# A change to a kernel

A Trainium2 kernel in raw Bass. Each change is traced through the code before it is run; then its result is given, and at the end why.

## The inputs

The reference program's inputs, by name, type and shape:

~~~text
L0_attn_x: float32 [4, 512, 128]
L0_attn_ln_g: float32 [128]
L0_attn_ln_b: float32 [128]
L0_attn_mh_g: float32 [8, 64]
L0_attn_mh_b: float32 [8, 64]
L0_attn_W_up_l: float32 [256, 128]
L0_attn_b_up_l: float32 [256]
L0_attn_W_up_r: float32 [512, 128]
L0_attn_b_up_r: float32 [512]
L0_attn_W_down: float32 [128, 512]
L0_attn_b_down: float32 [128]
L0_attn_conv_w: float32 [4]
L0_attn_conv_b: float32 []
L0_attn_W_skip: float32 [512, 256]
L0_attn_b_skip: float32 [512]
L0_attn_W_i: float32 [8, 256]
L0_attn_b_i: float32 [8]
L0_attn_W_f: float32 [8, 256]
L0_attn_b_f: float32 [8]
L0_attn_W_o: float32 [512, 256]
L0_attn_b_o: float32 [512]
L0_attn_W_q: float32 [512, 256]
L0_attn_b_q: float32 [512]
L0_attn_W_k: float32 [512, 256]
L0_attn_b_k: float32 [512]
L0_attn_W_v: float32 [512, 256]
L0_attn_b_v: float32 [512]
L0_ffn_w_router: float32 [128, 8]
L0_ffn_w1: float32 [8, 128, 512]
L0_ffn_b1: float32 [8, 512]
L0_ffn_w2: float32 [8, 512, 128]
L0_ffn_b2: float32 [8, 128]
~~~

## The kernel

This version passes the check below. Parts that the changes do not touch are left out, as marked.

~~~python
import math
from contextlib import ExitStack
import concourse.bass as bass
from concourse import mybir
F32 = mybir.dt.float32
F32R = mybir.dt.float32r
BF16 = mybir.dt.bfloat16
I32 = mybir.dt.int32
U32 = mybir.dt.uint32
ALU = mybir.AluOpType
ACT = mybir.ActivationFunctionType
AX_X = mybir.AxisListType.X
P = 128
D = 128
NT = 16
NB = 4
NC = 4
S = NC * P
NE = 8
F = 512
FC = F // P
NBLK = NT + NE - 1
W1C = F + FC
SLOT = D + 1
RING = 4
H = 8
HD = 64
HID = H * HD
# ... lines 29 to 34 stand in the diff
CAP = 15.0
NEG = -1.0e30
CONST = {}
# ... lines 38 to 51 left out
class Steps:
    def __init__(self, eng, sem):
        self.eng, self.sem, self.base, self.n = eng, sem, 0, 0
    def did(self, ins):
        ins.then_inc(self.sem, 1)
        self.n += 1
    def do(self, ins):
        self.did(ins)
        self.eng.wait_ge(self.sem, self.base + self.n)
    def settle(self):
        self.eng.wait_ge(self.sem, self.base + self.n)
    def loop(self, i, per):
        self.before = self.base + self.n
# ... lines 65 to 68 left out
def macaron(nc, x, consts, colpack, rowpack, w_router, w1, w2, b2, wul, wult, wurt, wqt, wkt, wskt, wvt, wot,
# ... lines 70 to 72 left out
    NFILL = -(-NSLOT // FROWS)
# ... lines 74 to 76 left out
    with ExitStack() as ctx:
        def sb(name, shape, dt=F32):
            return ctx.enter_context(nc.sbuf_tensor(name, shape, dt))
        def sem(name):
            return ctx.enter_context(nc.semaphore(name))
        bank = [ctx.enter_context(nc.psum_tensor(f"bank{i}", [P, 512], F32)) for i in range(8)]
        with ExitStack() as first:
            def whole(name, shape):
                return first.enter_context(nc.sbuf_tensor(name, shape, F32))
# ... lines 86 to 93 left out
        with ExitStack() as second:
            second.enter_context(nc.sbuf_tensor("BEFORE_XN1", [P, NE * FC * D + 4 * HID], F32))
# ... lines 96 to 109 left out
        WR, WRC = sb("WR", [P, NE]), sb("WRC", [P, NE])
# ... lines 111 to 126 left out
        def const(name):
            a, w = CONST[name]
            return K[:, a:a + w]
        def row(name, w):
            if name in BROW:
                return BROWS[:, BROW[name]:BROW[name] + w]
            return ROWS[:, ROW[name]:ROW[name] + w]
# ... lines 134 to 138 left out
        XNT = sb("XNT", [P, 4, 512])
        ST = sb("ST", [P, NT, 6])
        LNA = sb("LNA", [P, 8, NT])
        EX = sb("EX", [P, NT, NE])
        OH = sb("OH", [P, NT, NE])
        RT = sb("RT", [P, 8, NT])
# ... lines 145 to 150 left out
        EIDF = sb("EIDF", [P, 24])
        EID, ROWNO = sb("EID", [P, 24], I32), sb("ROWNO", [P, 24], I32)
        FILL1 = sb("FILL1", [P, FROWS, SLOT])
        TRIB, ONESB, OHB = sb("TRIB", [P, P], BF16), sb("ONESB", [P, P], BF16), sb("OHB", [P, 4, NE], BF16)
        CT = sb("CT", [P, 16, NE])
        ROWF = sb("ROWF", [P, 24])
        POS = sb("POS", [P, NT], U32)
        MHALF = sb("MHALF", [P, NT])
# ... lines 159 to 162 left out
        HT = sb("HT", [P, 2, FC, P])
# ... lines 164 to 204 left out
        SK = [HT[:, i, :, :].rearrange("p c t -> p (c t)") for i in range(2)] + [SK23[:, i, :] for i in range(2)]
# ... lines 206 to 208 left out
        H2 = w1r_flat[:, 0:HID].rearrange("p (h d) -> p h d", h=H)
# ... lines 210 to 212 left out
        HS = sb("HS", [P, 4, H])
# ... lines 214 to 219 left out
        ffn_loaded, folds_loaded, attn_loaded = sem("ffn_loaded"), sem("folds_loaded"), sem("attn_loaded")
        router_sum, router_ready = sem("router_sum"), sem("router_ready")
        cleared, constants_cast = sem("cleared"), sem("constants_cast")
        counted, picks_ready = sem("counted"), sem("picks_ready")
        bif_scaled, bif_full, carry_ready = sem("bif_scaled"), sem("bif_full"), sem("carry_ready")
        fill_made, out_stored = sem("fill_made"), sem("out_stored")
        slots_filled = [sem(f"slots_filled_{f}") for f in range(2)]
        dve_step, pool_step = sem("dve_step"), sem("pool_step")
        def per_ffn(name):
            return [sem(f"{name}_{f}") for f in range(2)]
        def per_ffn_ring(name, n=RING):
            return [[sem(f"{name}_{f}_{i}") for i in range(n)] for f in range(2)]
        var_ready, rstd_ready, xn_ready = per_ffn("var_ready"), per_ffn("rstd_ready"), per_ffn("xn_ready")
        shift_ready = per_ffn("shift_ready")
# ... lines 234 to 240 stand in the diff
        h_full, relu_act, relu_dve = per_ffn("h_full"), per_ffn("relu_act"), per_ffn("relu_dve")
        y_full, y_ready, y_sent = per_ffn("y_full"), per_ffn("y_ready"), per_ffn_ring("y_sent")
        y_loaded, ffn_done = per_ffn_ring("y_loaded"), per_ffn("ffn_done")
        folds_ready, fold_full, folds_split = sem("folds_ready"), sem("fold_full"), sem("folds_split")
        skip_bias_ready = sem("skip_bias_ready")
        attn_consts = sem("attn_consts")
        w2_loaded, w_high, w_low = sem("w2_loaded"), sem("w_high"), sem("w_low")
        xt_high, xc_high, xc_low = sem("xt_high"), sem("xc_high"), sem("xc_low")
        a_var, a_rstd, z_ready, u_ready = sem("a_var"), sem("a_rstd"), sem("z_ready"), sem("u_ready")
        ubd_ready = sem("ubd_ready")
        pj_full, pj_free = sem("pj_full"), [sem(f"pj_free_{i}") for i in range(2)]
        tr_full, tr_free = sem("tr_full"), sem("tr_free")
        tanh_ready, xc_ready, rows_ready = sem("tanh_ready"), sem("xc_ready"), sem("rows_ready")
        rth_ready, m3_ready = sem("rth_ready"), sem("m3_ready")
        dm_full, dm_free, st_full, pt_ready = sem("dm_full"), sem("dm_free"), sem("st_full"), sem("pt_ready")
        hv_full, hv_read, cs_ready, qs_ready = sem("hv_full"), sem("hv_read"), sem("cs_ready"), sem("qs_ready")
        cen_ready, sq_ready, hvar_ready = sem("cen_ready"), sem("sq_ready"), sem("hvar_ready")
        hn_ready, outg_ready = sem("hn_ready"), sem("outg_ready")
        PJ = bank[0:2]
# ... lines 260 to 278 stand in the diff
            return dm_full, b * NDM + DM_USES.index(use) + 1
        def dm_read_at(b, use):
# ... lines 281 to 283 left out
        def tr_read_at(b, use):
            return tr_free, tr_at(b, use) + 1
# ... lines 286 to 294 stand in the diff
            for j in range(NBLK % RING):
                turn(NBLK // RING * RING + j, j, NBLK // RING)
        GROUPS = [[(0, NT // 2), (NT // 2, NT)], [(0, NT - 4), (NT - 4, NT)]]
        TAIL = NBLK // RING * RING
        @block.sync
        def _(sp):
            for q in range(4):
                sp.dma_start(X[:, 4 * q:4 * q + 4, :], x_v[:, 4 * q:4 * q + 4, :]).then_inc(x_loaded[q], 16)
            sp.wait_ge(fill_made, 1)
            sp.dma_start(slots[0].rearrange("(p k) w -> p k w", p=P), FILL).then_inc(slots_filled[0], 16)
            sp.dma_start(COLS[:, :], colpack).then_inc(cols_loaded, 16)
            sp.dma_start(BROWS[0:1, :], rowpack[0:NBROW].unsqueeze(0)).then_inc(cols_loaded, 16)
            sp.dma_start(ROWS[:, :], rowpack[NBROW:NBROW + NROW].partition_broadcast(P)).then_inc(cols_loaded, 16)
            sp.dma_start(K[:, FIRST:], consts[:, FIRST:KEPT]).then_inc(consts_loaded, 16)
            sp.dma_start(W1[:, :, :], w1).then_inc(ffn_loaded, 16)
            sp.dma_start(W2[:, :, :, :], w2).then_inc(ffn_loaded, 16)
            sp.dma_start(B2[:, :, :], b2.partition_broadcast(P)).then_inc(ffn_loaded, 16)
            for f in range(2):
                if f == 1:
# ... lines 314 to 326 stand in the diff
                        return
# ... lines 328 to 342 stand in the diff
                for k in range(TAIL - RING, NBLK):
                    turn(k, k % RING, k // RING)
                for j in range(RING):
                    sp.wait_ge(y_sent[f][j], 16 * len(range(j, NBLK, RING)))
# ... lines 347 to 349 left out
            for g in range(4):
                sp.wait_ge(ffn_done[1], 4 * g + 4)
                sp.dma_start(out_v[:, 4 * g:4 * g + 4, :], X[:, 4 * g:4 * g + 4, :]).then_inc(out_stored, 16)
            sp.wait_ge(out_stored, 64)
        @block.gpsimd
        def _(pool):
            g = nc.gpsimd
            step = Steps(pool, pool_step)
# ... lines 358 to 373 left out
            def rstd(f, group):
                lo, hi = GROUPS[f][group]
                pool.wait_ge(var_ready[f], group + 1)
                g.tensor_tensor(LNA[:, 5, lo:hi], LNA[:, 4, lo:hi], MHALF[:, lo:hi], ALU.pow).then_inc(rstd_ready[f], 1)
            def token_numbers(f):
                step.do(g.tensor_copy(XN[f][:, :, D], const("token")))
            def scatter(f, lo, hi, done):
                for t in range(lo, hi):
                    g.indirect_dma_start(out=slots[f], out_offset=bass.IndirectOffsetOnAxis(ap=POS[:, t:t + 1], axis=0),
                                         in_=XN[f][:, t, :], in_offset=None).then_inc(done, 16)
            def ffn(f):
                if f == 0:
                    pool.wait_ge(first_loaded, 32)
                    g.tensor_copy(FILL[:, :, D], const("fill")).then_inc(fill_made, 1)
# ... lines 388 to 392 left out
                    pool.wait_ge(slots_filled[0], 16)
                    pool.wait_ge(pos_ready[0], 1)
# ... lines 395 to 408 stand in the diff
                for k in range(NBLK):
                    j = k % RING
# ... lines 411 to 414 left out
            def norms(b):
                pool.wait_ge(a_var, b + 1)
                g.tensor_tensor(LA[:, 6:8, :], LA[:, 4:6, :], MHALF[:, 0:8].rearrange("p (i j) -> p i j", i=2),
                                ALU.pow).then_inc(a_rstd, 1)
            def add_bdown(b):
# ... lines 420 to 425 stand in the diff
                step.do(g.tensor_tensor(HS[:, 3, :], HS[:, 2, :], MHALF[:, 0:H], ALU.pow))
                step.do(g.tensor_tensor(H2[:, :, :], H2[:, :, :],
                                        HS[:, 3, :].unsqueeze(2).to_broadcast([P, H, HD]), ALU.mult))
                step.do(g.tensor_tensor(H2[:, :, :], H2[:, :, :],
                                        row("mhg", HID).rearrange("p (h d) -> p h d", h=H), ALU.mult))
                pool.wait_ge(*pj_read_at(b, f"s{c}"))
                g.tensor_tensor(H2[:, :, :].rearrange("p h d -> p (h d)"), H2[:, :, :].rearrange("p h d -> p (h d)"),
                                SK[c], ALU.add).then_inc(hn_ready, 1)
            def sequence(b, last):
# ... lines 435 to 438 left out
                head_norm(b, 0)
                head_norm(b, 1)
# ... lines 441 to 447 stand in the diff
            add_bdown(0)
            with pool.Fori(0, NB - 1) as b:
# ... lines 450 to 455 left out
        def _(act):
# ... lines 457 to 459 left out
            for dst, src in ((WULT[:, :], wult), (WURT[:, :], wurt), (WVT[:, :, :], wvt), (WOT[:, :, :], wot),
# ... lines 461 to 482 stand in the diff
                    act.wait_ge(consts_loaded, 16)
                    a.activation(IDB[:, :], ident, ACT.Copy)
# ... lines 485 to 488 left out
                    a.activation(SELQ[:, :, :].rearrange("p c (h s) -> p (c h) s", h=H),
                                 PICK[:, :, :].rearrange("p c h -> p (c h)").unsqueeze(2).to_broadcast([P, NC * H, P]),
                                 ACT.Copy).then_inc(constants_cast, 1)
# ... lines 492 to 506 left out
                def turn(k, j, n):
                    if not (isinstance(k, int) and k + 2 >= NBLK):
                        x_block(k + 2, (j + 2) % RING)
                    if not (isinstance(k, int) and k + 1 >= NBLK):
                        relu(k + 1, (j + 1) % RING)
                x_block(0, 0)
# ... lines 513 to 518 stand in the diff
            def head_silu(b):
                act.wait_ge(xc_ready, b + 1)
                for j in range(2):
                    act.wait_ge(*pj_full_at(b, f"x{j}"))
                    i = pj_bank(f"x{j}")
                    a.activation(YH[:, j, :], PJ[i][:, :], ACT.Identity, scale=0.5, bias=HBX[:, j:j + 1])\
                     .then_inc(pj_free[i], 1)
                act.wait_ge(*pj_read_at(b, "x0"))
                act.wait_ge(*pj_read_at(b, "x1"))
# ... lines 528 to 537 left out
            def head_qk(b, m):
                use = f"q{m}" if m < 4 else f"k{m - 4}"
# ... lines 540 to 578 left out
            def squares(b, c):
                act.wait_ge(cen_ready, b * NC + c + 1)
                a.activation(SQ[:, :, :], H2[:, :, :], ACT.Square).then_inc(sq_ready, 1)
            def out_t(b, c):
                act.wait_ge(*tr_full_at(b, f"o{c}"))
                a.activation(OUTT[:, :, :].rearrange("p m t -> p (m t)"), TR[:, :], ACT.Copy, scale=0.5)\
                    .then_inc(tr_free, 1)
            def chunk(b, c, last):
                nxt = (b, c + 1) if c < NC - 1 else None if last else (b + 1, 0)
                if c:
# ... lines 589 to 603 stand in the diff
                if c == NC - 1 and not last:
# ... lines 605 to 607 left out
                    take(*nxt, "r")
# ... lines 609 to 616 stand in the diff
            def sequence(b, last):
                for c in range(NC):
                    chunk(b, c, last)
# ... lines 620 to 630 stand in the diff
                    head_columns(b + 1)
                    decays(b + 1, 0, 0)
                out_t(b, 3)
            def split_weights():
                act.wait_ge(y_full[0], NBLK)
                act.wait_ge(attn_consts, 1)
                act.wait_ge(attn_loaded, 64)
                for high, weights, scale in ((WQH, WQT, 1.0), (WKH, WKT, HD ** -0.5), (WSKH, WSKT, 1.0)):
                    a.activation(high[:, :, :], weights[:, :, :], ACT.Copy, scale=scale).then_inc(w_high, 1)
# ... lines 640 to 658 left out
        def _(pe):
            t_ = nc.tensor
            def mm(o, l, r, start=True, stop=True):
                return t_.matmul(o, l, r, start=start, stop=stop, skip_group_check=True)
            def mm3(o, l, r, start=True, stop=True):
                mm(o, l[0], r[0], start, False)
                mm(o, l[0], r[1], False, False)
                return mm(o, l[1], r[0], False, stop)
            def xn_channels(f, q):
# ... lines 668 to 704 stand in the diff
                n = NT - EARLY
                oh = OHB[:, :, :].rearrange("p t e -> p (t e)")
# ... lines 707 to 711 left out
                ins.then_inc(ranks_full[1], 1)
            def ffn(f):
# ... lines 714 to 723 left out
                else:
                    pe.wait_ge(onehot_ready[f], 1)
                    oh = OH[:, :, :].rearrange("p t e -> p (t e)")
# ... lines 727 to 772 left out
                def turn(k, j, n):
# ... lines 774 to 776 left out
                    if not (isinstance(k, int) and k + 1 >= NBLK):
                        up(k + 1, (j + 1) % RING)
                    down(k, j, e)
# ... lines 780 to 788 stand in the diff
                pe.wait_ge(dm_free, b * NDM + DM_USES.index(use) + 1)
                return DM
            def tr_wait(b, use):
                pe.wait_ge(tr_free, tr_at(b, use))
                return TR
            def head_z(b):
                pe.wait_ge(z_ready, b + 1)
                dst = pj_wait(b, "z")
# ... lines 797 to 799 left out
            def head_x(b):
                pe.wait_ge(*pj_read_at(b, "z"))
                for j in range(2):
                    at = slice(j * P, (j + 1) * P)
                    mm3(pj_wait(b, f"x{j}")[:, :], (WCH[:, at], WCL[:, at]), (XTH[:, :], XTL[:, :]))\
                        .then_inc(pj_full, 1)
            def head_gates(b):
                pe.wait_ge(xc_ready, b + 2)
                dst = pj_wait(b, "gates")
# ... lines 809 to 818 left out
            def head_qk(b, high, low, name, between=None):
                if name == "q":
                    pe.wait_ge(xc_low, b + 1)
                for m in range(4):
                    if m == 1 and between:
                        between()
                    dst = pj_wait(b, f"{name}{m}")
                    for j in range(2):
                        at = slice(m * P, (m + 1) * P)
# ... lines 828 to 830 left out
            def head_columns(b):
                pe.wait_ge(rows_ready, b + 1)
                dst = dm_wait(b, "columns")
# ... lines 834 to 837 left out
            def k_tokens(b, c):
                dst = tr_wait(b, f"k{c}")
# ... lines 840 to 842 left out
            def project(b, c, what):
                at = slice(c * P, (c + 1) * P)
# ... lines 845 to 849 left out
                dst = pj_wait(b, f"{what}{c}")
# ... lines 851 to 890 left out
            def to_state(b, c):
                pe.wait_ge(*pj_read_at(b, f"v{c}"))
                pe.wait_ge(*tr_read_at(b, f"k{c}"))
                dst = tr_wait(b, f"u{c}")
# ... lines 895 to 906 left out
            def transpose_out(b, c):
                pe.wait_ge(outg_ready, b * NC + c + 2)
                dst = tr_wait(b, f"o{c}")
# ... lines 910 to 912 left out
            def down_out(b, c):
                dst = tr_wait(b, f"d{c}")
# ... lines 915 to 917 left out
            def chunk(b, c, last):
# ... lines 919 to 923 left out
                else:
# ... lines 925 to 952 stand in the diff
                if more:
# ... lines 954 to 967 stand in the diff
                head_columns(b)
# ... lines 969 to 1003 left out
        def _(dve):
            v = nc.vector
            step = Steps(dve, dve_step)
            do, did = step.do, step.did
            def bc(ap, shape):
                return ap.unsqueeze(len(ap.shape)).to_broadcast(shape)
# ... lines 1010 to 1024 left out
            def layer_moments(f, group):
                lo, hi = GROUPS[f][group]
# ... lines 1027 to 1037 left out
            def shift(f, group):
                lo, hi = GROUPS[f][group]
                dve.wait_ge(rstd_ready[f], group + 1)
                v.scalar_tensor_tensor(out=LNA[:, 6, lo:hi], in0=LNA[:, 0, lo:hi], scalar=-1.0, in1=LNA[:, 5, lo:hi],
                                       op0=ALU.mult, op1=ALU.mult).then_inc(shift_ready[f], 1)
            def ffn(f):
                if f == 0:
                    dve.wait_ge(first_loaded, 32)
                    router()
                    layer_moments(0, 0)
# ... lines 1048 to 1069 stand in the diff
                do(v.tensor_tensor(OH[:, lo:hi, :], OH[:, lo:hi, :], rev, ALU.mult))
# ... lines 1071 to 1088 stand in the diff
                                        TOTE[:, :, :].rearrange("p e t -> p (e t)"), 0.0, ALU.mult, ALU.add))
                do(v.tensor_copy(CT[:, 1, :], INCL[:, :, EARLY - 1]))
                do(v.tensor_tensor(INCL[:, :, :], INCL[:, :, :], TOTE[:, :, :], ALU.subtract))
                do(v.tensor_tensor(INCL[:, :, :], INCL[:, :, :], bc(CT[:, 0, :], [P, NE, NT]), ALU.add))
                do(v.tensor_tensor(RK[:, 0:EARLY, :], EARLY_RANKS[:, 0:n].rearrange("p (t e) -> p t e", e=NE),
                                   INCL[:, :, 0:EARLY].rearrange("p e t -> p t e"), ALU.add))
# ... lines 1095 to 1101 stand in the diff
                do(v.tensor_reduce(CT[:, 2, :], CMP[:, :, :], AX_X, ALU.add))
                do(v.tensor_scalar(CT[:, 2, :], CT[:, 2, :], -1.0, None, ALU.add))
                do(v.tensor_tensor_scan(CT[:, 3, :], const("ones")[:, 0:NE], CT[:, 2, :], 0.0, ALU.mult, ALU.add))
                did(v.tensor_tensor(CT[:, 4, :], CT[:, 2, :], CT[:, 3, :], ALU.subtract))
                did(v.tensor_scalar(CT[:, 9, :], CT[:, 2, :], -1.0, float(REGION), ALU.mult, ALU.add))
                step.settle()
# ... lines 1108 to 1113 stand in the diff
                did(v.tensor_reduce(EIDF[:, at:at + n], BE[:, 0:n, :], AX_X, ALU.add))
                step.settle()
                do(v.tensor_tensor(BE[:, 0:n, :], BE[:, 0:n, :],
                                   CT[:, 9, :].unsqueeze(1).to_broadcast([P, n, NE]), ALU.mult))
                do(v.tensor_reduce(ROWF[:, at:at + n], BE[:, 0:n, :], AX_X, ALU.add))
                do(v.tensor_tensor(ROWF[:, at:at + n], ROWF[:, at:at + n], const("blk")[:, 0:n], ALU.add))
# ... lines 1120 to 1137 stand in the diff
                did(v.tensor_tensor(CT[:, 7, :], CT[:, 6, :], CT[:, 4, :], ALU.subtract))
                did(v.tensor_scalar(CT[:, 9, :], CT[:, 6, :], -1.0, float(REGION), ALU.mult, ALU.add))
                step.settle()
# ... lines 1141 to 1156 stand in the diff
                do(v.tensor_copy(TOTE[:, :, :], bank[2][:, P:2 * P].rearrange("p (t e) -> p e t", e=NE)))
                do(v.tensor_tensor_scan(INCL[:, :, :].rearrange("p e t -> p (e t)"), const("reset16"),
                                        TOTE[:, :, :].rearrange("p e t -> p (e t)"), 0.0, ALU.mult, ALU.add))
                do(v.tensor_tensor(CMP[:, :, :], bc(INCL[:, :, NT - 1], [P, NE, NT]),
                                   const("thr").unsqueeze(1).to_broadcast([P, NE, NT]), ALU.is_gt))
                did(v.tensor_tensor(INCL[:, :, :], INCL[:, :, :], TOTE[:, :, :], ALU.subtract))
                do(v.tensor_reduce(EB[:, 0, :], CMP[:, :, :], AX_X, ALU.add))
                do(v.tensor_tensor_scan(EB[:, 1, :], const("ones")[:, 0:NE], EB[:, 0, :], 0.0, ALU.mult, ALU.add))
                do(v.tensor_tensor(EB[:, 2, :], EB[:, 1, :], EB[:, 0, :], ALU.subtract))
                do(v.scalar_tensor_tensor(out=INCL[:, :, :], in0=bc(EB[:, 2, :], [P, NE, NT]), scalar=float(P),
                                          in1=INCL[:, :, :], op0=ALU.mult, op1=ALU.add))
                do(v.tensor_tensor(RK[:, :, :], bank[2][:, 0:P].rearrange("p (t e) -> p t e", e=NE),
                                   INCL[:, :, :].rearrange("p e t -> p t e"), ALU.add))
# ... lines 1170 to 1176 stand in the diff
                do(v.tensor_reduce(EIDF[:, :], BE[:, :, :], AX_X, ALU.add))
                do(v.tensor_scalar(EIDF[:, :], EIDF[:, :], float(NE - 1), None, ALU.min))
                v.tensor_copy(EID[:, :], EIDF[:, :]).then_inc(eid_ready[f], 1)
                dve.wait_ge(eid_ready[f], 1)
            def blocks(f):
                def copy_idx(k, j):
# ... lines 1183 to 1187 left out
                    else:
                        at = CONST["fill"][0]
# ... lines 1190 to 1207 left out
                def turn(k, j, n):
# ... lines 1209 to 1216 left out
                copy_w1(0, 0)
                copy_w1(1, 1)
# ... lines 1219 to 1227 stand in the diff
                    scale_norm(0)
                    combine(0, 1)
# ... lines 1230 to 1270 left out
            def attn_setup():
# ... lines 1272 to 1274 left out
                do(v.tensor_scalar(TZ[0:1, :], const("ones")[0:1, :], col("g", 0, 0, 1), -1.0, ALU.mult, ALU.mult))
# ... lines 1276 to 1302 left out
                did(v.tensor_copy(ONESR[:, :], const("ones")[0:65, :]))
# ... lines 1304 to 1367 left out
                do(v.tensor_tensor_scan(FL[:, 0, :], const("ones"), F15[:, :], 0.0, ALU.mult, ALU.add))
# ... lines 1369 to 1422 left out
            def centre(b, c):
# ... lines 1424 to 1435 left out
                dve.wait_ge(hv_read, n + 2)
                dve.wait_ge(*pj_read_at(b, f"o{c}"))
                flat = H2[:, :, :].rearrange("p h d -> p (h d)")
# ... lines 1439 to 1443 left out
                 .then_inc(cen_ready, 1)
            def variance(b, c):
# ... lines 1446 to 1451 stand in the diff
                if c:
                    dve.wait_ge(*tr_full_at(b, f"o{c - 1}"))
# ... lines 1454 to 1459 left out
            def chunk(b, c, last):
                more = c < NC - 1
                if c:
                    weigh(b, c, 0)
                else:
                    take_k(b, 0)
                if c >= 2:
                    update_x(b, c - 2)
                if c:
                    variance(b, c - 1)
                if more:
                    take_k(b, c + 1)
# ... lines 1472 to 1478 stand in the diff
                    take_r(b + 1, 0)
                if more:
                    take_r(b, c + 1)
                if last and c == 0:
# ... lines 1483 to 1488 stand in the diff
                    new_state(b, c)
# ... lines 1490 to 1498 left out
            def sequence(b, last):
                for c in range(NC):
                    chunk(b, c, last)
                if not last:
# ... lines 1503 to 1517 stand in the diff
            reset_state()
# ... lines 1519 to 1532 left out
def _shape_constants(np):
    k = np.zeros((P, NCONST), np.float32)
    def put(name, a):
        at, w = CONST[name]
# ... lines 1537 to 1594 left out
~~~

## The check

Each version is built for the chip and then run in the instruction-level simulator with its race detector on. The run must end, and the outputs must be finite and agree with the reference within bounds. A version can fail by a data race, a semaphore race, a deadlock, NaN or inf, wrong values, a read of memory that it has not written, or a refusal by the build. The simulator fills memory that was never written with NaN and refuses most reads of bytes that still belong to an earlier tile. The race detector takes semaphore waits and drains, with what follows from them, as order. Queue order serves between TensorE's matmuls and transposes, except in the row-tile case below; on another engine it does not order a compute instruction's write after an earlier compute instruction's read, whatever the distance. It also counts as data races, when nothing orders them, two engines on one PSUM bank and 32-partition quadrant, reads included; two matmuls from different row tiles of one tiling mode into one bank and quadrant; and two Pool instructions in which different Q7 cores both read or both write the same 16 partitions, the cores being counted from each operand's start partition. A wait on an engine's compute instruction covers its earlier compute instructions. Most reads of SBUF or PSUM bytes last written under another tensor's name are refused, padding included.

## Change 1, to the kernel above

~~~diff
--- before.py
+++ after.py
@@ -29,6 +29,7 @@
 NP_ = H // 2
 EARLY = NT - 4
 AHEAD = 5
+AMID = 4
 REGION = NT
 NSLOT = NE * REGION + NBLK - AHEAD
 FROWS = 4
@@ -234,7 +235,7 @@
         xt_full, xt_copied, logits_full = per_ffn("xt_full"), per_ffn("xt_copied"), per_ffn("logits_full")
         shifted, exp_ready, onehot_ready = per_ffn("shifted"), per_ffn("exp_ready"), per_ffn("onehot_ready")
         ranks_full, pos_ready, scattered = per_ffn("ranks_full"), per_ffn("pos_ready"), per_ffn("scattered")
-        scattered_early = sem("scattered_early")
+        scattered_early, last_rstd = sem("scattered_early"), sem("last_rstd")
         eid_ready, xb_loaded = per_ffn("eid_ready"), per_ffn_ring("xb_loaded")
         xbt_full, xbt_copied, w1_copied = per_ffn("xbt_full"), per_ffn("xbt_copied"), per_ffn("w1_copied")
         idx_copied = per_ffn("idx_copied")
@@ -260,19 +261,22 @@
         TR, DM = bank[2], bank[3]
         SB = bank[4:6]
         NB_ = bank[6:8]
-        EARLY_LOGITS, EARLY_RANKS = bank[1], bank[0]
-        LATE_LOGITS, LATE_RANKS = bank[0][:, 0:NT * NE], bank[0][:, 2 * P:3 * P]
+        EARLY_LOGITS, EARLY_RANKS = PJ[1], PJ[0]
+        LATE_LOGITS, LATE_RANKS = bank[6], bank[7]
         PJ_USES = ["z", "x0", "x1", "v0", "o0", "gates", "r0", "q0", "q1", "q2", "q3", "k0", "k1", "k2", "k3", "s0",
                    *(f"{what}{c}" for c in range(1, NC) for what in "vors")]
         NPJ = len(PJ_USES)
+        LAST_USES = [*PJ_USES[:20], "xt0", "xt1", *PJ_USES[20:24], "xt2", "lg", *PJ_USES[24:28], "rk"]
+        def pj_uses(b):
+            return LAST_USES if isinstance(b, int) and b == NB - 1 else PJ_USES
         TR_USES = ["k0", "k1", "u0", "k2", "u1", "o0", "d0", "k3", "u2", "o1", "d1", "o2", "d2", "o3", "d3"]
         NTR = len(TR_USES)
         def pj_bank(use):
-            return PJ_USES.index(use) % 2
+            return LAST_USES.index(use) % 2
         def pj_full_at(b, use):
-            return pj_full, b * NPJ + PJ_USES.index(use) + 1
+            return pj_full, b * NPJ + pj_uses(b).index(use) + 1
         def pj_read_at(b, use):
-            return pj_free[pj_bank(use)], b * (NPJ // 2) + PJ_USES.index(use) // 2 + 2
+            return pj_free[pj_bank(use)], b * (NPJ // 2) + pj_uses(b).index(use) // 2 + 2
         DM_USES = ["carry", "columns", *(f"{what}{c}" for c in range(NC) for what in ("even", "odd", "state"))]
         NDM = len(DM_USES)
         def dm_full_at(b, use):
@@ -286,9 +290,11 @@
         def tr_full_at(b, use):
             return tr_full, tr_at(b, use)
         block = ctx.enter_context(nc.Block())
-        def over_blocks(eng, turn):
+        def over_blocks(eng, turn, between=None):
             for j in range(RING):
                 turn(j, j, 0)
+            if between:
+                between()
             with eng.Fori(1, NBLK // RING) as n:
                 for j in range(RING):
                     turn(RING * n + j, j, n)
@@ -314,13 +320,13 @@
                     for i in range(NFILL):
                         rows = slots[1][i * FROWS * P:(i + 1) * FROWS * P, :]
                         sp.dma_start(rows.rearrange("(p k) w -> p k w", p=P), FILL1[:, :, :]).then_inc(slots_filled[1], 16)
-                    sp.wait_ge(pj_full, NB * NPJ)
+                    sp.wait_ge(*pj_full_at(NB - 1, "s3"))
                     sp.dma_start(W2[:, :, :, :], w2).then_inc(w2_loaded, 16)
-                def load_block(k, j):
+                def row_of(k):
                     if f == 1:
-                        row = sp.value_load(ROWNO[0:1, bass.ds(k, 1)], min_val=0, max_val=(NSLOT - 1) * P)
-                    else:
-                        row = k * P
+                        return sp.value_load(ROWNO[0:1, bass.ds(k, 1)], min_val=0, max_val=(NSLOT - 1) * P)
+                    return k * P
+                def load_block(k, j, row):
                     sp.dma_start(XB[:, j, :], slots[f][bass.ds(row, P), :]).then_inc(xb_loaded[f][j], 16)
                 def turn(k, j, n):
                     if isinstance(k, int) and k + RING >= NBLK:
@@ -328,15 +334,18 @@
                     sp.wait_ge(xbt_full[f], k + 1)
                     sp.wait_ge(idx_copied[f], k + 1)
                     if f == 1 and j == AHEAD - RING:
+                        sp.wait_ge(eid_ready[f], 2)
                         sp.wait_ge(scattered[f], 16 * (NT - EARLY))
-                    load_block(k + RING, j)
+                    load_block(k + RING, j, row_of(k + RING))
                 if f == 0:
                     sp.wait_ge(scattered[f], 16 * NT)
                 else:
                     sp.wait_ge(eid_ready[f], 1)
+                first = [row_of(j) for j in range(RING)]
+                if f == 1:
                     sp.wait_ge(scattered_early, 16 * EARLY)
                 for j in range(RING):
-                    load_block(j, j)
+                    load_block(j, j, first[j])
                 with sp.Fori(0, TAIL // RING - 1) as n:
                     for j in range(RING):
                         turn(RING * n + j, j, n)
@@ -395,14 +404,7 @@
                     pool.wait_ge(xn_ready[0], NT)
                     scatter(0, 0, NT, scattered[0])
                 else:
-                    pool.wait_ge(pj_full, NB * NPJ)
-                    token_numbers(1)
-                    pool.wait_ge(slots_filled[1], 16 * NFILL)
-                    pool.wait_ge(pos_ready[1], 1)
-                    pool.wait_ge(xn_ready[1], EARLY)
-                    scatter(1, 0, EARLY // 2, scattered_early)
                     rstd(1, 1)
-                    scatter(1, EARLY // 2, EARLY, scattered_early)
                     pool.wait_ge(pos_ready[1], 2)
                     pool.wait_ge(xn_ready[1], NT)
                     scatter(1, EARLY, NT, scattered[1])
@@ -420,6 +422,9 @@
                 pool.wait_ge(u_ready, b + 1)
                 g.tensor_tensor(UB[:, :, :], UB[:, :, :],
                                 row("bdown", D).unsqueeze(1).to_broadcast([P, 4, D]), ALU.add).then_inc(ubd_ready, 1)
+            def last_norm():
+                pool.wait_ge(hvar_ready, NB * NC)
+                g.tensor_tensor(HS[:, 3, :], HS[:, 2, :], MHALF[:, 0:H], ALU.pow).then_inc(last_rstd, 1)
             def head_norm(b, c):
                 n = b * NC + c
                 pool.wait_ge(hvar_ready, n + 1)
@@ -441,7 +446,18 @@
                 if not last:
                     add_bdown(b + 1)
                 head_norm(b, 2)
-                head_norm(b, 3)
+                if not last:
+                    head_norm(b, 3)
+                    return
+                pool.wait_ge(*pj_full_at(b, "s3"))
+                token_numbers(1)
+                pool.wait_ge(slots_filled[1], 16 * NFILL)
+                pool.wait_ge(pos_ready[1], 1)
+                pool.wait_ge(xn_ready[1], AMID)
+                scatter(1, 0, AMID, scattered_early)
+                last_norm()
+                pool.wait_ge(xn_ready[1], EARLY)
+                scatter(1, AMID, EARLY, scattered_early)
             ffn(0)
             pool.wait_ge(cols_loaded, 48)
             norms(0)
@@ -461,22 +477,32 @@
                              (WIFT[:, :, :], wift)):
                 act.dma_start(dst, src).then_inc(folds_loaded, 16)
             def xn_channels(f, q):
-                act.wait_ge(xt_full[f], q + 1)
-                a.activation(XNT[:, q, :], bank[q % 2][:, :], ACT.Copy).then_inc(xt_copied[f], 1)
+                if f == 0:
+                    act.wait_ge(xt_full[f], q + 1)
+                    done = xt_copied[f]
+                elif q < 3:
+                    act.wait_ge(*pj_full_at(NB - 1, f"xt{q}"))
+                    done = pj_free[q % 2]
+                else:
+                    act.wait_ge(xt_full[f], 1)
+                    done = xt_copied[f]
+                a.activation(XNT[:, q, :], bank[q % 2][:, :], ACT.Copy).then_inc(done, 1)
             def layer_norm(f, group):
                 act.wait_ge(shift_ready[f], group + 1)
                 for t in range(*GROUPS[f][group]):
                     a.activation(XN[f][:, t, 0:D], X[:, t, :], ACT.Identity, scale=LNA[:, 5, t:t + 1],
                                  bias=LNA[:, 6, t:t + 1]).then_inc(xn_ready[f], 1)
+            def exponentials(f):
+                act.wait_ge(shifted[f], 1)
+                a.activation(EX[:, :, :], EX[:, :, :], ACT.Exp).then_inc(exp_ready[f], 1)
             def ffn(f):
                 for q in range(3 * f, 4):
                     xn_channels(f, q)
                 if f == 0:
                     layer_norm(0, 0)
                 layer_norm(f, 1)
-                act.wait_ge(shifted[f], 1 + f)
-                a.activation(EX[:, :, :], EX[:, :, :], ACT.Exp).then_inc(exp_ready[f], 1)
                 if f == 0:
+                    exponentials(0)
                     for dst, src in ((WQT[:, :, :], wqt), (WKT[:, :, :], wkt), (WSKT[:, :, :], wskt),
                                      (WDT[:, :, :], wdt)):
                         act.dma_start(dst, src).then_inc(attn_loaded, 16)
@@ -513,6 +539,8 @@
                 x_block(1, 1)
                 relu(0, 0)
                 over_blocks(act, turn)
+                if f == 1:
+                    exponentials(1)
             def head_in(b):
                 act.wait_ge(*pj_full_at(b, "z"))
                 a.activation(XTH[:, :], PJ[0][:, :], ACT.Copy).then_inc(xt_high, 1)
@@ -589,15 +617,11 @@
                     decays(b, c, 0)
                 if c >= 2:
                     out_t(b, c - 2)
-                if last and c == 3:
-                    xn_channels(1, 0)
                 if nxt:
                     take(*nxt, "v")
                 decays(b, c, 1)
                 if c:
                     squares(b, c - 1)
-                if last and c == 3:
-                    xn_channels(1, 1)
                 if nxt:
                     take(*nxt, "o")
                 state_decays(b, c)
@@ -609,8 +633,12 @@
                 if c < NC - 1:
                     take(*nxt, "s")
                 elif last:
+                    layer_norm(1, 0)
+                if last and c == 0:
+                    xn_channels(1, 0)
+                    xn_channels(1, 1)
+                if last and c == 1:
                     xn_channels(1, 2)
-                    layer_norm(1, 0)
                 if c == 2 and not last:
                     head_in(b + 1)
                     head_silu(b + 1)
@@ -620,11 +648,12 @@
                 if not last:
                     for m in range(3):
                         head_qk(b + 1, m)
+                if last:
+                    out_t(b, 2)
                 squares(b, 3)
                 if not last:
                     head_qk(b + 1, 3)
-                out_t(b, 2)
-                if not last:
+                    out_t(b, 2)
                     for m in range(4, 8):
                         head_qk(b + 1, m)
                     take(b + 1, 0, "s")
@@ -668,37 +697,42 @@
                 if f == 0:
                     pe.wait_ge(x_loaded[q], 16)
                 else:
-                    pe.wait_ge(*tr_read_at(NB - 1 if q == 3 else NB - 2, "d3"))
+                    pe.wait_ge(*tr_read_at(q, "d3"))
                 if f == 1 and q == 3:
-                    pe.wait_ge(shifted[f], 1)
+                    pe.wait_ge(*pj_read_at(NB - 1, "lg"))
+                elif f == 1:
+                    pj_wait(NB - 1, f"xt{q}")
                 elif q >= 2:
                     pe.wait_ge(xt_copied[f], q - 1)
-                elif f == 1:
-                    pe.wait_ge(*pj_read_at(NB - 1, PJ_USES[NPJ - 2 + q]))
                 for j in range(4):
                     ins = t_.transpose(bank[q % 2][:, j * P:(j + 1) * P], X[:, 4 * q + j, :], ident)
-                ins.then_inc(xt_full[f], 1)
+                ins.then_inc(pj_full if f == 1 and q < 3 else xt_full[f], 1)
             def logits(f, q):
-                pe.wait_ge(xt_copied[f], q + 1)
                 if f == 0:
                     dst = bank[3]
+                    pe.wait_ge(xt_copied[f], q + 1)
                     pe.wait_ge(router_ready, 1)
-                elif q < 3:
-                    dst = EARLY_LOGITS
-                    pe.wait_ge(xt_copied[f], 2)
                 else:
                     dst = LATE_LOGITS
-                    pe.wait_ge(pos_ready[f], 1)
+                    pe.wait_ge(xt_copied[f], 1)
+                    pe.wait_ge(hv_read, NB * NC + 1)
                 for t in range(4 * q, 4 * q + 4):
                     ins = mm(dst[:, t * NE:(t + 1) * NE], XNT[:, q, t % 4 * P:(t % 4 + 1) * P], WRC[:, :])
                 ins.then_inc(logits_full[f], 1)
+            def early_logits():
+                for q in range(3):
+                    pe.wait_ge(*pj_read_at(NB - 1, f"xt{q}"))
+                dst = pj_wait(NB - 1, "lg")
+                for t in range(EARLY):
+                    ins = mm(dst[:, t * NE:(t + 1) * NE], XNT[:, t // 4, t % 4 * P:(t % 4 + 1) * P], WRC[:, :])
+                ins.then_inc(pj_full, 1)
             def early_ranks():
                 pe.wait_ge(onehot_ready[1], 1)
-                pe.wait_ge(xt_copied[1], 3)
+                pj_wait(NB - 1, "rk")
                 oh = OH[:, 0:EARLY, :].rearrange("p t e -> p (t e)")
                 n = EARLY * NE
                 mm(EARLY_RANKS[:, 0:n], const("tri"), oh)
-                mm(EARLY_RANKS[:, n:2 * n], const("ones"), oh).then_inc(ranks_full[1], 1)
+                mm(EARLY_RANKS[:, n:2 * n], const("ones"), oh).then_inc(pj_full, 1)
             def late_ranks():
                 pe.wait_ge(onehot_ready[1], 2)
                 pe.wait_ge(constants_cast, 1)
@@ -780,9 +814,9 @@
                 turn_x(0, 0, 0)
                 turn_x(1, 1, 0)
                 up(0, 0)
-                over_blocks(pe, turn)
+                over_blocks(pe, turn, lambda: pe.wait_ge(eid_ready[f], 1 + f))
             def pj_wait(b, use):
-                u = PJ_USES.index(use)
+                u = pj_uses(b).index(use)
                 pe.wait_ge(pj_free[u % 2], b * (NPJ // 2) + u // 2 + 1)
                 return PJ[u % 2]
             def dm_wait(b, use):
@@ -925,28 +959,21 @@
                     k_tokens(b, 0)
                 if c >= 2:
                     transpose_out(b, c - 2)
-                if last and c == 3:
-                    xn_channels(1, 0)
                 if nxt:
                     project(*nxt, "v")
                 decays(b, c, 1)
                 if last and c == 3:
+                    early_ranks()
                     state_decays(b, c)
                 if c >= 2:
                     down_out(b, c - 2)
                 if nxt:
                     project(*nxt, "o")
-                if last and c == 3:
-                    xn_channels(1, 1)
                 if more:
                     k_tokens(b, c + 1)
                 elif not last:
                     head_gates(b + 1)
-                if last and c == 3:
-                    logits(1, 0)
-                    xn_channels(1, 2)
-                    logits(1, 1)
-                else:
+                if not (last and c == 3):
                     state_decays(b, c)
                 if nxt:
                     project(*nxt, "r")
@@ -954,14 +981,17 @@
                     project(b, c + 1, "s")
                 if c == 2 and not last:
                     head_z(b + 1)
+                if last and c == 0:
+                    xn_channels(1, 0)
+                    xn_channels(1, 1)
+                if last and c == 1:
+                    xn_channels(1, 2)
                 from_state(b, c)
                 if more:
                     to_state(b, c)
-                if last and c == 3:
-                    logits(1, 2)
                 values(b, c)
-                if last and c == 3:
-                    early_ranks()
+                if last and c == 1:
+                    early_logits()
                 if c == 2 and not last:
                     head_x(b + 1)
             def open_sequence(b):
@@ -1048,22 +1078,22 @@
                 layer_moments(f, 1)
                 if f == 0:
                     shift(0, 0)
-                if f == 1:
+                    first_route()
+                    shares(0)
+                    attn_setup()
+                    dve.wait_ge(ffn_loaded, 48)
+                else:
                     late_route()
-                else:
-                    first_route()
+                blocks(f)
+            def shares(f):
                 dve.wait_ge(exp_ready[f], 1)
                 did(v.tensor_reduce(RT[:, 2, :], EX[:, :, :], AX_X, ALU.add))
                 step.settle()
                 do(v.reciprocal(RT[:, 3, :], RT[:, 2, :]))
                 did(v.tensor_scalar(RT[:, 3, :], RT[:, 3, :], 0.5, None, ALU.mult))
-                if f == 0:
-                    attn_setup()
-                dve.wait_ge(ffn_loaded, 48)
-                blocks(f)
+                step.settle()
             def choose(f, lo, hi, logits, onehot):
                 n = hi - lo
-                dve.wait_ge(logits_full[f], -(-hi // 4))
                 do(v.tensor_reduce(RT[:, 0, lo:hi], logits, AX_X, ALU.max))
                 do(v.tensor_tensor(OH[:, lo:hi, :], logits, bc(RT[:, 0, lo:hi], [P, n, NE]), ALU.is_equal))
                 rev = const("rev").unsqueeze(1).to_broadcast([P, n, NE])
@@ -1071,18 +1101,18 @@
                 do(v.tensor_reduce(RT[:, 1, lo:hi], OH[:, lo:hi, :], AX_X, ALU.max))
                 v.tensor_tensor(onehot, rev, bc(RT[:, 1, lo:hi], [P, n, NE]), ALU.is_equal)\
                     .then_inc(onehot_ready[f], 1)
-            def shift_logits(f, lo, hi, logits):
-                n = hi - lo
-                do(v.tensor_tensor(EX[:, lo:hi, :], logits, bc(RT[:, 0, lo:hi], [P, n, NE]), ALU.subtract))
-                v.tensor_tensor(EX[:, lo:hi, :], EX[:, lo:hi, :], bc(LNA[:, 5, lo:hi], [P, n, NE]), ALU.mult)\
-                    .then_inc(shifted[f], 1)
+            def below_top(lo, hi, logits):
+                return v.tensor_tensor(EX[:, lo:hi, :], logits, bc(RT[:, 0, lo:hi], [P, hi - lo, NE]), ALU.subtract)
+            def scale_logits(f):
+                v.tensor_tensor(EX[:, :, :], EX[:, :, :], bc(LNA[:, 5, :], [P, NT, NE]), ALU.mult).then_inc(shifted[f], 1)
             def early_choice():
                 lgt = EARLY_LOGITS[:, 0:EARLY * NE].rearrange("p (t e) -> p t e", e=NE)
+                dve.wait_ge(*pj_full_at(NB - 1, "lg"))
                 choose(1, 0, EARLY, lgt, OH[:, 0:EARLY, :])
+                below_top(0, EARLY, lgt).then_inc(pj_free[pj_bank("lg")], 1)
             def early_route():
-                lgt = EARLY_LOGITS[:, 0:EARLY * NE].rearrange("p (t e) -> p t e", e=NE)
                 n = EARLY * NE
-                dve.wait_ge(ranks_full[1], 1)
+                dve.wait_ge(*pj_full_at(NB - 1, "rk"))
                 did(v.tensor_scalar(CT[:, 0, :], const("rev"), -float(REGION * P), float(NE * REGION * P), ALU.mult, ALU.add))
                 do(v.tensor_copy(TOTE[:, :, 0:EARLY], EARLY_RANKS[:, n:2 * n].rearrange("p (t e) -> p e t", e=NE)))
                 do(v.tensor_tensor_scan(INCL[:, :, :].rearrange("p e t -> p (e t)"), const("reset16"),
@@ -1095,7 +1125,6 @@
                 do(v.tensor_tensor(RK[:, 0:EARLY, :], RK[:, 0:EARLY, :], OH[:, 0:EARLY, :], ALU.mult))
                 do(v.tensor_reduce(RT[:, 4, 0:EARLY], RK[:, 0:EARLY, :], AX_X, ALU.add))
                 v.tensor_copy(POS[:, 0:EARLY], RT[:, 4, 0:EARLY]).then_inc(pos_ready[1], 1)
-                shift_logits(1, 0, EARLY, lgt)
             def early_blocks():
                 do(v.tensor_tensor(CMP[:, :, :], bc(CT[:, 1, :], [P, NE, NT]),
                                    const("thr").unsqueeze(1).to_broadcast([P, NE, NT]), ALU.is_ge))
@@ -1108,6 +1137,12 @@
                 do(v.tensor_scalar(CT[:, 4, :], CT[:, 4, :], float(AHEAD), 0.0, ALU.add, ALU.max))
                 do(v.tensor_tensor(CT[:, 4, :], CT[:, 4, :], CT[:, 2, :], ALU.min))
                 table(0, AHEAD, CT[:, 3, :])
+                numbers(0, AHEAD)
+            def numbers(at, n):
+                did(v.tensor_scalar(ROWNO[:, at:at + n], ROWF[:, at:at + n], float(P), None, ALU.mult))
+                do(v.tensor_scalar(EIDF[:, at:at + n], EIDF[:, at:at + n], float(NE - 1), None, ALU.min))
+                v.tensor_copy(EID[:, at:at + n], EIDF[:, at:at + n]).then_inc(eid_ready[1], 1)
+                dve.wait_ge(eid_ready[1], 2 if at else 1)
             def table(at, n, ends):
                 do(v.tensor_tensor(BE[:, 0:n, :], bc(const("blk")[:, 0:n], [P, n, NE]),
                                    ends.unsqueeze(1).to_broadcast([P, n, NE]), ALU.is_ge))
@@ -1120,18 +1155,20 @@
             def late_route():
                 n = NT - EARLY
                 lgt = LATE_LOGITS[:, EARLY * NE:NT * NE].rearrange("p (t e) -> p t e", e=NE)
+                did(v.tensor_tensor(CT[:, 10, :], CT[:, 0, :], CT[:, 1, :], ALU.add))
+                dve.wait_ge(logits_full[1], 1)
                 choose(1, EARLY, NT, lgt, OHB[:, :, :])
-                did(v.tensor_tensor(CT[:, 10, :], CT[:, 0, :], CT[:, 1, :], ALU.add))
+                shift(1, 1)
+                did(below_top(EARLY, NT, lgt))
                 step.settle()
-                dve.wait_ge(ranks_full[1], 2)
+                dve.wait_ge(ranks_full[1], 1)
                 do(v.tensor_tensor(RK[:, EARLY:NT, :], LATE_RANKS[:, 0:n * NE].rearrange("p (t e) -> p t e", e=NE),
                                    CT[:, 10, :].unsqueeze(1).to_broadcast([P, n, NE]), ALU.add))
                 do(v.tensor_tensor(RK[:, EARLY:NT, :], RK[:, EARLY:NT, :], OHB[:, :, :], ALU.mult))
                 do(v.tensor_reduce(RT[:, 4, EARLY:NT], RK[:, EARLY:NT, :], AX_X, ALU.add))
                 v.tensor_copy(POS[:, EARLY:NT], RT[:, 4, EARLY:NT]).then_inc(pos_ready[1], 1)
                 do(v.tensor_tensor(CT[:, 5, :], LATE_RANKS[:, n * NE:(n + 1) * NE], CT[:, 1, :], ALU.add))
-                shift(1, 1)
-                shift_logits(1, EARLY, NT, lgt)
+            def late_blocks():
                 do(v.tensor_tensor(CMP[:, :, :], bc(CT[:, 5, :], [P, NE, NT]),
                                    const("thr").unsqueeze(1).to_broadcast([P, NE, NT]), ALU.is_gt))
                 do(v.tensor_reduce(CT[:, 6, :], CMP[:, :, :], AX_X, ALU.add))
@@ -1141,16 +1178,12 @@
                 did(v.tensor_tensor(CT[:, 9, 0:NE - 1], CT[:, 9, 0:NE - 1], CT[:, 4, 1:NE], ALU.add))
                 do(v.tensor_tensor_scan(CT[:, 8, :], const("ones")[:, 0:NE], CT[:, 7, :], 0.0, ALU.mult, ALU.add))
                 table(AHEAD, NBLK - AHEAD, CT[:, 8, :])
-                did(v.tensor_scalar(ROWF[:, AHEAD:NBLK], ROWF[:, AHEAD:NBLK], CT[:, 4, 0:1], None, ALU.add))
-                did(v.tensor_scalar(EIDF[:, 0:NBLK], EIDF[:, 0:NBLK], float(NE - 1), None, ALU.min))
-                step.settle()
-                did(v.tensor_scalar(ROWNO[:, 0:NBLK], ROWF[:, 0:NBLK], float(P), None, ALU.mult))
-                step.settle()
-                v.tensor_copy(EID[:, 0:NBLK], EIDF[:, 0:NBLK]).then_inc(eid_ready[1], 1)
-                dve.wait_ge(eid_ready[1], 1)
+                do(v.tensor_scalar(ROWF[:, AHEAD:NBLK], ROWF[:, AHEAD:NBLK], CT[:, 4, 0:1], None, ALU.add))
+                numbers(AHEAD, NBLK - AHEAD)
             def first_route():
                 f = 0
                 logits = bank[3][:, 0:NT * NE].rearrange("p (t e) -> p t e", e=NE)
+                dve.wait_ge(logits_full[f], 4)
                 choose(f, 0, NT, logits, OH[:, :, :])
                 shift(f, 1)
                 dve.wait_ge(ranks_full[f], 1)
@@ -1170,7 +1203,8 @@
                 do(v.tensor_tensor(RK[:, :, :], RK[:, :, :], OH[:, :, :], ALU.mult))
                 do(v.tensor_reduce(RT[:, 4, :], RK[:, :, :], AX_X, ALU.add))
                 v.tensor_copy(POS[:, :], RT[:, 4, :]).then_inc(pos_ready[f], 1)
-                shift_logits(f, 0, NT, logits)
+                do(below_top(0, NT, logits))
+                scale_logits(0)
                 gate_masks()
                 do(v.tensor_tensor(BE[:, :, :], bc(const("blk"), [P, 24, NE]),
                                    EB[:, 1, :].unsqueeze(1).to_broadcast([P, 24, NE]), ALU.is_ge))
@@ -1219,9 +1253,14 @@
                 copy_idx(0, 0)
                 relu(0, 0)
                 copy_w1(2, 2)
+                if f == 1:
+                    late_blocks()
                 over_blocks(dve, turn)
                 if f == 0:
                     low_weights()
+                else:
+                    scale_logits(1)
+                    shares(1)
                 combine(f, 0)
                 if f == 0:
                     norm_moments(0)
@@ -1446,6 +1485,13 @@
                 dve.wait_ge(sq_ready, b * NC + c + 1)
                 do(v.tensor_reduce(HS[:, 1, :], SQ[:, :, :], AX_X, ALU.add))
                 v.tensor_scalar(HS[:, 2, :], HS[:, 1, :], 1.0 / HD, 1e-6, ALU.mult, ALU.add).then_inc(hvar_ready, 1)
+            def last_norm():
+                dve.wait_ge(last_rstd, 1)
+                flat = H2[:, :, :].rearrange("p h d -> p (h d)")
+                do(v.tensor_tensor(H2[:, :, :], H2[:, :, :], bc(HS[:, 3, :], [P, H, HD]), ALU.mult))
+                do(v.tensor_tensor(flat, flat, row("mhg", HID), ALU.mult))
+                dve.wait_ge(*pj_read_at(NB - 1, "s3"))
+                v.tensor_tensor(flat, flat, SK[3], ALU.add).then_inc(hn_ready, 1)
             def gate(b, c):
                 dve.wait_ge(hn_ready, b * NC + c + 2)
                 dve.wait_ge(*pj_read_at(b, f"r{c}"))
@@ -1472,7 +1518,7 @@
                 weigh(b, c, 1)
                 scale_q(b, c)
                 if last and c == 3:
-                    early_choice()
+                    early_route()
                 if c == 3 and not last:
                     low_xc(b + 1)
                     gate_scans(b + 1)
@@ -1483,6 +1529,7 @@
                     layer_moments(1, 0)
                 if last and c == 2:
                     shift(1, 0)
+                    early_choice()
                 if c == 0 and not last:
                     norm_moments(b + 1)
                 if more:
@@ -1503,15 +1550,15 @@
                     reset_state()
                     gate_rows(b + 1)
                 variance(b, 3)
-                if last:
-                    early_route()
                 update_x(b, 2)
                 if last:
-                    early_blocks()
+                    last_norm()
                 gate(b, 3)
                 if not last:
                     add_u(b + 1)
                     weigh(b + 1, 0, 0)
+                else:
+                    early_blocks()
                 update_x(b, 3)
             ffn(0)
             add_u(0)
~~~

### Trace

1. The diff, in its order.
- Constants and semaphores: `AMID = 4` and `last_rstd`.
- Banks: early logits on PJ[1], early ranks on PJ[0], late logits on bank 6, late ranks on bank 7.
- `LAST_USES` adds xt0, xt1, xt2, lg and rk to the projection sequence of b = 3, and `pj_uses` feeds the `pj_full` and `pj_free` counts.
- `over_blocks` takes a `between` hook.
- SP: W2 reload after s3, `row_of` split from `load_block`, and an `eid_ready` wait of 2.
- Pool: the second FFN's early scatter moves into the last `sequence`, and `last_norm` computes HS[3].
- ACT: xn_channels 0 and 1 go to chunk 0 and 2 to chunk 1. The exponentials go after the blocks and `out_t(b, 2)` moves up.
- PE: the same transposes move, `early_logits` comes at the end of chunk 1, and `early_ranks` in chunk 3.
- DVE: `early_choice` goes to chunk 2, `early_route` to chunk 3, and `early_blocks` after `gate(b, 3)`. `late_blocks`, `numbers`, `scale_logits`, `shares` and `last_norm` are split out or new.

2. Numbers of the use list. `PJ_USES` has 16 + 12 = 28 names, so each bank has 14 per sequence. In `LAST_USES`, s1 is 19, xt0 20, xt1 21, v2 22, o2 23, r2 24, s2 25, xt2 26, lg 27, v3 28, o3 29, r3 30, s3 31, rk 32. Does `pj_bank`, which always uses `LAST_USES`, give old uses the wrong bank? The insertions are two and two names, so parity is kept. xt0 and xt2 fall on bank 0 and xt1 on bank 1, matching `bank[q % 2]`. lg is on PJ[1] and rk on PJ[0], matching the aliases.

3. Does PE issue in that order? In chunk 0 of b = 3 it projects v1, o1, r1, s1, then xt0, xt1. Chunk 1 has v2, o2, r2, s2, xt2, and after `values` lg. Chunk 2 has v3, o3, r3, s3. Chunk 3 has rk. The order agrees, so `pj_full` values name the right uses.

4. X and XNT in the moved transposes. `pe.wait_ge(*tr_read_at(q, "d3"))` asks for the last down output of sequence q to have been read. For q = 0, 1, 2 that is an earlier sequence than b = 3, so the count is reachable. The visible body does not show the X write beside that increment, but this wait names the matching sequence. ACT copies xt0 and xt1 after its chunk 0 takes and xt2 after its chunk 1 takes, and adds one to `pj_free[q % 2]` each. The bank waits ahead of xt0, xt1 and xt2 are for r1, s1 and r2, and the engines that read these need nothing that PE issues after those waits, so this part has no cycle.

5. `early_logits`. It waits for xt0 at `pj_free[0]` >= 42 + 10 + 2 = 54, xt1 at `pj_free[1]` >= 54, and xt2 at `pj_free[0]` >= 42 + 13 + 2 = 57. `pj_wait(NB - 1, "lg")` asks `pj_free[1]` >= 42 + 13 + 1 = 56, that is, s2 read. ACT takes s2 before its `xn_channels(1, 2)`, so all four are met. PE issues lg and adds to `pj_full`, giving 84 + 28 = 112.

6. Who frees lg, and who needs it free? The only increment is on DVE in `early_choice`: `below_top(0, EARLY, lgt).then_inc(pj_free[pj_bank("lg")], 1)`. Before it, `pj_free[1]` holds the opening 1, 42 from three sequences, and 13 from uses 1, 3, ... 25 of the last one: 56. The next bank 1 use is o3, u = 29. `pj_wait` there asks 42 + 14 + 1 = 57. So PE stops at `project(b, 3, "o")` in chunk 2 until DVE has run `early_choice`.

7. Does DVE reach `early_choice` without anything PE issues after that stop? From v3 to s3 the PE text of chunk 2 is v3, `decays(b, 2, 1)`, `down_out(b, 0)`, o3, `k_tokens(b, 3)`, state_decays, r3, s3. Everything from o3 on waits behind the stop, because PE's sequencer takes its waits in program order.

8. DVE chunk 2 for last = True runs `weigh(b, 2, 0)`, `update_x(b, 0)`, `variance(b, 1)`, `take_k(b, 3)`, `weigh(b, 2, 1)`, `scale_q(b, 2)`, `take_r(b, 3)`, then `shift(1, 0)` and `early_choice()`. `update_x(b, 0)` needs d0, issued before o3, and is satisfied. `variance(b, 1)` needs ACT's squares of chunk 1, whose input comes from earlier work.

9. `take_k(b, 3)` is next. Its body is left out; by name and index it takes the transposed keys of use k3, whose producer is `k_tokens(b, 3)` with `tr_wait(b, "k3")`. The other end is visible: `to_state` takes `tr_wait(b, "u2")`, and k3 stands right before u2 in `TR_USES`, so somebody reads k3, and `take_k` is the DVE function for it. On PE, `k_tokens(b, 3)` stands after `project(*nxt, "o")`. Could k3 have been made earlier? `TR_USES` puts k3 after d0, and the chunk 2 call is the only one with c + 1 = 3. DVE therefore waits for an instruction behind o3.

10. A second link. `take_r(b, 3)` also precedes `early_choice`, and its body is also left out. r3 is use 30, projected after o3. Whether DVE reads PSUM itself or uses ACT's result, anything derived from r3 is behind the same stop. So even if `take_k` asked nothing of k3, the cycle would close through r3.

11. Could ACT break the ring? ACT frees projection uses only after their `pj_full` counts, and o3's count 84 + 30 = 114 cannot come. `xn_channels` frees xt1 (already counted among the 13) and not lg. No other line adds to `pj_free[1]` for lg. The ring is: PE at o3 needs lg freed; lg is freed by DVE `early_choice`; DVE stands at `take_k(b, 3)`, then `take_r(b, 3)`; both need PE past o3.

12. Did the old order avoid this? There `early_choice` read logits that were not a counted projection use and stood in chunk 3, so o3 asked only for s2. The new count is what makes o3 depend on DVE.

13. Remaining places, briefly. rk (bank 0, u = 32) asks 42 + 16 + 1 = 59, that is, r3 read, which would be met in chunk 3. `late_blocks` runs after the first `copy_w1` calls and before `over_blocks`; PE's hook waits `eid_ready` at 2, which `numbers(AHEAD, ...)` supplies. SP loads block 5 after the same value. `last_norm` on Pool reads HS[2] after `hvar_ready` 16 and DVE reads HS[3] after `last_rstd`. Late logits on bank 6 wait `hv_read` NB * NC + 1. None of these is reached before chunk 2 of the last sequence.

14. Anything earlier? Up to lg the changed accesses are the xt transposes, their ACT copies and the logits matmuls, each behind a bank count from steps 4 and 5. No race shows there. The forecast is a hang in the last sequence, chunk 2, on every schedule, since engine program order fixes both ends. The one reservation is the unseen bodies of `take_k` and `take_r`; two independent links would both have to be absent for the kernel to go on.

Verdict before the run: it deadlocks (chance of passing: 4 in 100).

### Result

The version deadlocked.

~~~text
DeadlockException: Deadlock detected!
simulate(): machine quiescent with 45 timeline(s) still parked — deadlock:
  core 0 I-1443: parked on SemWait { wait: SyncWait { sync_type: semaphore, id: 215, ant_name: Some("pj_full"), wait_mode: sem_ge_imm, wait_value: Some(114), wait_reg: None }, receive_overhead_ns: 8 }
  core 0 I-184: parked on SemWait { wait: SyncWait { sync_type: semaphore, id: 215, ant_name: Some("pj_full"), wait_mode: sem_ge_imm, wait_value: Some(116), wait_reg: None }, receive_overhead_ns: 0 }
  core 0 I-3200: parked on SemWait { wait: SyncWait { sync_type: semaphore, id: 217, ant_name: Some("pj_free_1"), wait_mode: sem_ge_imm, wait_value: Some(57), wait_reg: None }, receive_overhead_ns: 29 }
~~~

## Trying a fix

Steps 6 to 11 found this ring: `pj_free_1` parked at 57 is PE's `pj_wait` for o3, and `pj_full` at 114 matches ACT's take of o3; 116 matches SP's s3 wait. The shown message omits DVE. The repair must free lg before `take_k(b, 3)`.

~~~diff
--- before.py
+++ after.py
@@ -1514,4 +1514,6 @@
                 if c:
                     variance(b, c - 1)
+                if last and c == 2:
+                    early_choice()
                 if more:
                     take_k(b, c + 1)
@@ -1530,5 +1532,4 @@
                 if last and c == 2:
                     shift(1, 0)
-                    early_choice()
                 if c == 0 and not last:
                     norm_moments(b + 1)
~~~

lg is issued at the end of PE's chunk 1, and `early_choice` does not use the result of `shift(1, 0)`. ACT parked at 114 has already passed `squares(b, 1)`, so `variance(b, 1)` can finish before the moved call. DVE then raises `pj_free_1` to 57 and o3 proceeds. Order on DVE stays ahead of `early_route`. The remaining risk is a later race or count that the hang hid, in chunk 3 or the second FFN. Chance of passing: 77 in 100.

The patched version passed the check.

The pass confirms that freeing lg before `take_k(b, 3)` breaks the ring, and the check found no later fault that the hang had hidden; the patched version was not run on a chip. Reading 114 as ACT's wait rests on the left-out body of `take`. The patch cures the fault and keeps the early logits in chunk 1, but o3 still waits for `early_choice`. That the repair must free lg before `take_k(b, 3)` was too strict: any change that lets PE pass o3 without a DVE step that itself needs PE past o3 breaks this ring.

## Why change 1 failed

The deciding rule comes from the code: each engine meets its waits in program order, and a projection use waits for the previous use of its bank. Before the change o3 followed s2 on its bank, and the early logits were outside that count. A chip would hang too; the Trainium skill's page on debugging hangs names unsatisfiable semaphore waits as a cause.

The trace in hindsight. The forecast of a deadlock was right, and steps 6 to 9 decided it. Recounted, 54, 57 and 56 in step 5, 112, 114 and 59 all hold. Steps 9 and 10 rested on the left-out bodies of `take_k` and `take_r`. The patched version puts `early_choice` before both calls, and before `weigh(b, 2, 1)`, `scale_q(b, 2)` and `shift(1, 0)` as well, so its pass does not tell which of these calls held DVE. Step 13's places lay beyond the hang; the patched version ran through them and the check found no second fault.

To carry over. When a transient result joins a counted bank rotation, find the next use of that bank and check that the engine releasing the result needs, before that release, nothing that the producer issues at or after that use.
